# A change to a kernel

A Trainium2 kernel in raw Bass. Each change is traced through the code before it is run; then its result is given, and at the end why.

## The inputs

From the reference program:

~~~python
kernel_name = 'mk_flamingo_gated_d1_seqx_r4_957b65'
~~~

The reference program's inputs, by name, type and shape:

~~~text
x: float32 [4, 512, 512]
ctx_2048: float32 [4, 1601, 512]
g_xattn: float32 [1]
g_ffn: float32 [1]
L0_xattn_q_w: float32 [512, 512]
L0_xattn_q_b: float32 [512]
L0_xattn_k_w: float32 [512, 512]
L0_xattn_k_b: float32 [512]
L0_xattn_v_w: float32 [512, 512]
L0_xattn_v_b: float32 [512]
L0_xattn_k_img_w: float32 [512, 512]
L0_xattn_k_img_b: float32 [512]
L0_xattn_v_img_w: float32 [512, 512]
L0_xattn_v_img_b: float32 [512]
L0_xattn_o_w: float32 [512, 512]
L0_xattn_o_b: float32 [512]
L0_xattn_norm_q_w: float32 [512]
L0_xattn_norm_k_w: float32 [512]
L0_xattn_norm_k_img_w: float32 [512]
L0_ffn_w_gate: float32 [512, 8]
L0_ffn_w_gate_up: float32 [8, 512, 512]
L0_ffn_w_down: float32 [8, 256, 512]
L0_ffn_w_sh_gate_up: float32 [512, 2048]
L0_ffn_w_sh_down: float32 [1024, 512]
~~~

## The kernel

This version passes the check below. Parts that the changes do not touch are left out, as marked.

~~~python
import numpy as np
from contextlib import ExitStack
import concourse.bass as bass
from concourse import mybir
F32 = mybir.dt.float32
F32R = mybir.dt.float32r
U32 = mybir.dt.uint32
ACT = mybir.ActivationFunctionType
ALU = mybir.AluOpType
AX = mybir.AxisListType
NB = 4
D = 512
LQ = 512
NTXT, NIMG = 1344, 257
NK = NTXT + NIMG
NKP = NK + 1
NKT = 13
SCALE = 1.0 / float(np.sqrt(np.float32(32.0)))
NE = 8
class Queue:
    def __init__(self, eng, sem):
        self.eng, self.sem, self.n, self.seen = eng, sem, 0, {}
# ... lines 23 to 27 left out
    def do(self, fn, *waits, mark=True):
        self.wait(*waits)
        ins = fn(self.eng)
        if mark:
            ins.then_inc(self.sem, 1)
            self.n += 1
            return (self.sem, self.n)
        return None
    def dma(self, slot, fn, *waits):
        self.wait(*waits)
        fn(self.eng).then_inc(slot.sem, 16)
        slot.n += 16
        return (slot.sem, slot.n)
class Slot:
    def __init__(self, sem):
        self.sem, self.n = sem, 0
class Banks:
    def __init__(self, banks):
        self.banks, self.at, self.readers = banks, 0, [[] for _ in banks]
    def take(self):
        i = self.at % len(self.banks)
        self.at += 1
        r, self.readers[i] = self.readers[i], []
        return self.banks[i], i, r
    def read_by(self, i, handle):
        self.readers[i].append(handle)
def flamingo_program(nc, ap):
    ctx = ExitStack()
    with ctx:
        def sem(name):
            return ctx.enter_context(nc.semaphore(name))
        PE, DVE, ACTQ, POOL, SP = (Queue(e, sem(n)) for e, n in (
            (nc.tensor, "c_pe"), (nc.vector, "c_dve"), (nc.scalar, "c_act"), (nc.gpsimd, "c_pool"), (nc.sync, "c_sp")))
        slots = []
        def slot(name):
            slots.append(Slot(sem(name)))
            return slots[-1]
        def sb(stack, name, shape, dt):
            return stack.enter_context(nc.sbuf_tensor(name, shape, dt))
        ps = ctx.enter_context(nc.psum_tensor("ps", [128, 8, 512], F32))
        KHd = nc.dram_tensor("KHd", (NB, D, NKP), F32).ap()
        KLd = nc.dram_tensor("KLd", (NB, D, NKP), F32).ap()
        Vd = nc.dram_tensor("Vd", (NB, NK, D), F32).ap()
        QHd = nc.dram_tensor("QHd", (NB, D, LQ), F32).ap()
        QLd = nc.dram_tensor("QLd", (NB, D, LQ), F32).ap()
        def barrier():
            h = [(q.sem, q.n) for q in (PE, DVE, ACTQ, POOL) if q.n] + [(s.sem, s.n) for s in slots if s.n]
            for q in (PE, DVE, ACTQ, POOL, SP):
                q.wait(*h)
        def three(out, ah, al, bh, bl, first, last, *waits):
            PE.do(lambda e: e.matmul(out, ah, bh, start=first, stop=False), *waits, mark=False)
            PE.do(lambda e: e.matmul(out, ah, bl, start=False, stop=False), mark=False)
            return PE.do(lambda e: e.matmul(out, al, bh, start=False, stop=last), mark=last)
        ident = sb(ctx, "ident", [128, 128], F32)
        acc = sb(ctx, "acc", [128, 16, D], F32)
        tg = sb(ctx, "tg", [128, 2], F32)
        gin = sb(ctx, "gin", [128, 2], F32)
        st3 = sb(ctx, "st3", [128, 16, 12], F32)
        h_st3 = {}
        s_c = slot("s_c")
        h_id = SP.dma(s_c, lambda e: e.dma_start(ident[:], ap["ident"]))
        SP.dma(s_c, lambda e: e.dma_start(gin[:, 0:1], ap["g_xattn"].partition_broadcast(128)))
# ... lines 90 to 108 stand in the diff
        xn = sb(p1, "xn", [128, 2, D], F32)
        st = sb(p1, "st", [128, 8, 8], F32)
        bst = sb(p1, "bst", [128, 4, 6], F32)
        s_ob = slot("s_ob")
# ... lines 113 to 137 stand in the diff
            nonlocal nst
            r = nst % 8
            nst += 1
            a = ACTQ.do(lambda e: e.activation(junk[:rows], src, ACT.Square, accum_out=st[:rows, r, 0:1]),
                        row_wait, st_last[r], (ACTQ.sem, ACTQ.n))
            b_ = DVE.do(lambda e: e.tensor_scalar(st[:rows, r, 1:2], st[:rows, r, 0:1], 1.0 / D, 1e-6, ALU.mult, ALU.add), a)
            return r, ACTQ.do(lambda e: e.activation(st[:rows, r, 2:3], st[:rows, r, 1:2], ACT.Sqrt), b_)
        def rms_scale(src, rows, root, parts):
            r, c = root
            d = DVE.do(lambda e: e.reciprocal(st[:rows, r, 3:4], st[:rows, r, 2:3]), c)
            for p0, p1_, nw in parts:
# ... lines 149 to 155 stand in the diff
            bank, i, free = tr.take()
            for g in range(4):
                h = PE.do(lambda e, g=g: e.transpose(ps[:, bank, g * 128:g * 128 + rows], src[:, g * 128:g * 128 + 128], ident[:rows, :rows]),
                          src_wait, h_id, *free, mark=(g == 3))
            v = ps[:, bank, :].rearrange("p (g s) -> p g s", g=4)[:, :, 0:rows]
            a = ACTQ.do(lambda e: e.activation(hi, v, ACT.Copy), h, *dst_waits)
            d = DVE.do(lambda e: e.tensor_sub(lo, v, hi.bitcast(F32)), a, *dst_waits)
            tr.read_by(i, a)
            tr.read_by(i, d)
            return a, d, h
        xn_free = [None] * 2
        ch_free = [None] * 2
        q_pending = []
        q_done = []
        def finish_q(b, t, slot3, hnorm):
            s, c0 = (t // 2) % 2, 128 * (t % 2)
            a, d, ht = transposed(kf[:, slot3, :], 128, hnorm, sth[:, s, :, c0:c0 + 128], stl[:, s, :, c0:c0 + 128], st_free[s])
# ... lines 173 to 189 left out
        h_xn, h_xT, roots, scaled, h_q1 = {}, {}, {}, {}, {}
        KF = {}
        for i in range(-2, 18):
# ... lines 193 to 199 left out
            if 0 <= k < 16:
                xs = k % 2
                a, d, ht = transposed(xn[:, xs, :], 128, h_xn[k], ch[:, xs, :, 0:128], cl[:, xs, :, 0:128], [ch_free[xs]])
                xn_free[xs] = ht
                h_xT[k] = (a, d)
            k = i
            if 0 <= k < 16:
# ... lines 207 to 213 stand in the diff
                nkf += 1
                h = DVE.do(lambda e: e.tensor_tensor(kf[:, s3, :], ps[:, bank, :], bias[:, QB, :], ALU.add), hq, h_bias, kf_free[s3])
                mm.read_by(bi, h)
                roots[k] = rms_root(kf[:, s3, :], 128, h)
            k = i - 1
            if 0 <= k < 16:
                scaled[k] = rms_scale(kf[:, KF[k], :], 128, roots[k], [(0, 128, QNW)])
# ... lines 221 to 344 stand in the diff
        s_m2 = [slot(f"s_m2{i}") for i in range(2)]
        s_c2 = slot("s_c2")
        NG = 4 * NB
        kst_free = [[] for _ in range(2)]
# ... lines 349 to 357 stand in the diff
                return d[b, rows, :].rearrange("(j p) s -> p j s", p=32)
# ... lines 359 to 385 stand in the diff
            s = G % 2
            last = {}
            units = []
            for j in range(4):
                for qt in range(4):
                    for c, (c0, c1) in enumerate(CH):
                        def unit(qt=qt, j=j, c=c, c0=c0, c1=c1):
                            bank, i, free = ra.take()
                            h = PE.do(lambda e: e.matmul(ps[:, bank, 0:c1 - c0], Qst[s][0:96, j, 128 * qt:128 * qt + 128],
                                                         Kst[s][0:96, j, c0:c1], start=True, stop=True), h_k[G, j // 2], h_q[G], *free)
                            h = DVE.do(lambda e: e.reduce_max(mp[:, 4 * qt + j, c:c + 1], ps[:, bank, 0:c1 - c0], AX.X), h, last.get("mpfree"))
                            ra.read_by(i, h)
                            last["h"] = h
                            last["pe"] = (PE.sem, PE.n)
                        units.append(unit)
            hs = []
            def negated():
                a = DVE.do(lambda e: e.tensor_reduce(mx[:, :, 0], mp[:, :, 0:3], axis=AX.X, op=ALU.max), last["h"], mdone.get(("mn", G - 1)))
                b_ = DVE.do(lambda e: e.tensor_copy(mx[:, :, 1], mp[:, :, 3]), last["h"])
                for k in range(2):
                    c = DVE.do(lambda e, k=k: e.tensor_scalar(mn[:, :, 2 * k], mx[:, :, k], -1.0, None, ALU.mult), a, b_)
                    hs.append(DVE.do(lambda e, k=k: e.scalar_tensor_tensor(mn[:, :, 2 * k + 1], mx[:, :, k], -1.0, mn[:, :, 2 * k].bitcast(F32), ALU.mult, ALU.subtract), c))
            def rows_of_m():
                bank, i, free = ra.take()
                for qt in range(4):
                    h = PE.do(lambda e, qt=qt: e.transpose(ps[0:16, bank, 128 * qt:128 * qt + 128],
                                                           mn[:, 4 * qt:4 * qt + 4, :].bitcast(F32), ident[:]), *hs, *free, mark=(qt == 3))
                mdone[("mn", G)] = h
                h = DVE.do(lambda e: e.tensor_copy(mrow[:], ps[0:16, bank, :]), h, mdone.get(("row", G - 1)))
                ra.read_by(i, h)
                for j in range(4):
# ... lines 417 to 430 stand in the diff
        due = []
        def project(b, h6):
            for t in range(4):
                bank, i, free = ra.take()
                for kk in range(4):
                    h = three(ps[:, bank, :], aTh[:, kk, 128 * t:128 * t + 128], aTl[:, kk, 128 * t:128 * t + 128],
                              Woh[:, kk, :], Wol[:, kk, :], kk == 0, kk == 3, *h6, h_wos, *free)
# ... lines 438 to 453 left out
        for G in range(NG):
            b, g, s = G // 4, G % 4, G % 2
            units = []
            if G + 1 < NG:
                units, negated, rows = max_units(G + 1)
            pslot, hexp, p_used = {}, {}, {}
            nu = 0
            h_sacc = None
            def unit(n):
                nonlocal nu
                for _ in range(n):
# ... lines 465 to 480 stand in the diff
                for j in range(4):
                    h = PE.do(lambda e: e.matmul(ps[32 * j:32 * j + 32, bank, :], w(j), pt[p0:p1_, j, :], start=first, stop=last,
                                                 tile_position=(p0, 32 * j)), *waits, *(o_free if first else []), mark=(j == 3))
                return h
            def weigh(kt, p0, p1_, first, last):
                h = heads(6, lambda j: Vg[s][p0:p1_, kt, 32 * j:32 * j + 32], P[pslot[kt]], p0, p1_, first, last, h_v[G], *hexp[kt])
                p_used[kt] = h
# ... lines 488 to 493 left out
            def add_on_pool(kt):
# ... lines 495 to 498 left out
                x = P[pslot[ON_POOL[0]]] if i == 1 else sacc
                w = hexp[ON_POOL[0]] if i == 1 else [h_sacc]
                h_sacc = POOL.do(lambda e: e.tensor_tensor(sacc[:], x[:], P[pslot[kt]][:], ALU.add), *w, *hexp[kt], sacc_free)
                if i == 1:
                    p_free[pslot[ON_POOL[0]]].append(h_sacc)
                p_free[pslot[kt]].append(h_sacc)
            for kt in range(NKT):
# ... lines 506 to 516 stand in the diff
                    project(*due.pop())
# ... lines 518 to 536 stand in the diff
                        rows()
# ... lines 538 to 551 stand in the diff
            o_free = [h1, h3, h4]
            ot_free = h4
            h5 = DVE.do(lambda e: e.reciprocal(rr[:], pp[:]), h4)
            hc = POOL.do(lambda e: e.tensor_tensor(oi[:], oi[:], ot[:], ALU.add), h1, h3)
            hd = POOL.do(lambda e: e.tensor_tensor(oi[:], oi[:], rr[:], ALU.mult), hc, h5)
            ot_free = hd
# ... lines 558 to 563 stand in the diff
        barrier()
        p3 = ExitStack()
        xTh = sb(p3, "xTh", [128, 4, 2048], F32R)
# ... lines 567 to 577 stand in the diff
        xn3 = sb(p3, "xn3", [128, 2, D], F32)
        gtr = sb(p3, "gtr", [128, 4, NE], F32)
        gth = sb(p3, "gth", [128, 4, NE], F32R)
        gtl = sb(p3, "gtl", [128, 4, NE], F32R)
        iot = sb(p3, "iot", [128, NE], F32)
        cmb = sb(p3, "cmb", [128, 16, NE], F32)
        lg = sb(p3, "lg", [128, 16, NE], F32)
        lm = sb(p3, "lm", [128, 16, NE], F32)
        li = sb(p3, "li", [128, 16, NE], U32)
        wt = sb(p3, "wt", [128, 16, 8], F32)
# ... lines 588 to 591 left out
        h_gts = DVE.do(lambda e: e.tensor_sub(gtl[:], gtr[:], gth[:].bitcast(F32)), a)
        NX = 12
        raw3_free = []
        wx_free = [[], []]
        h_wx = {}
        def load_expert(x):
            nonlocal raw3_free
            s = ORDER.index(x) % 2
            if x < NE:
                h = SP.dma(s_gu, lambda e: e.dma_start(gur[0][:], ap["w_gate_up"][x].rearrange("(k p) f -> p k f", p=128)), *raw3_free)
                h = SP.dma(s_gu, lambda e: e.dma_start(dnr[0][:], ap["w_down"][x].rearrange("(k p) h -> p k h", p=128)))
            else:
                y = x - NE
                w = ap["w_sh_gate_up"].rearrange("(k p) f -> p k f", p=128)
# ... lines 606 to 615 stand in the diff
        a = DVE.do(lambda e: e.tensor_scalar(st3[:, :, 8], st3[:, :, 7], 1e-5, None, ALU.add), h_st3[15])
        c = ACTQ.do(lambda e: e.activation(st3[:, :, 9], st3[:, :, 8], ACT.Sqrt), a)
        h_rs = DVE.do(lambda e: e.reciprocal(st3[:, :, 10], st3[:, :, 9]), c)
        load_expert(ORDER[0])
        tr3 = Banks([5, 6])
        h_xt, xn3_free, h_xn3 = [], [None] * 2, {}
        def normed(k):
            xs = k % 2
            h_xn3[k] = DVE.do(lambda e: e.tensor_scalar(xn3[:, xs, :], acc[:, k, :], st3[:, k, 6:7], st3[:, k, 10:11], ALU.subtract, ALU.mult), h_rs, xn3_free[xs])
        normed(0)
        for k in range(16):
            xs = k % 2
            bank, i, free = tr3.take()
            for g in range(4):
                h = PE.do(lambda e: e.transpose(ps[:, bank, 128 * g:128 * g + 128], xn3[:, xs, 128 * g:128 * g + 128], ident[:]), h_xn3[k], *free, mark=(g == 3))
            xn3_free[xs] = h
            if k + 1 < 16:
                normed(k + 1)
            v = ps[:, bank, :].rearrange("p (g s) -> p g s", g=4)
            hi, lo = xTh[:, :, 128 * k:128 * k + 128], xTl[:, :, 128 * k:128 * k + 128]
            a = ACTQ.do(lambda e: e.activation(hi, v, ACT.Copy), h)
            d = DVE.do(lambda e: e.tensor_sub(lo, v, hi.bitcast(F32)), a)
# ... lines 638 to 656 stand in the diff
            a = DVE.do(lambda e: e.tensor_scalar(wt[:, :, 4], wt[:, :, 3], tg[:, 1:2], None, ALU.mult), a)
            a = DVE.do(lambda e: e.tensor_tensor(wt[:, :, 5], wt[:, :, 4], wt[:, :, 1], ALU.mult), a)
            a = DVE.do(lambda e: e.tensor_copy(wt[:, :, 6:8], li[:, :, 0:2]), a)
            for k in range(16):
                d = DVE.do(lambda e: e.tensor_scalar(lg[:, k, :], iot[:], wt[:, k, 7:8], wt[:, k, 5:6], ALU.is_equal, ALU.mult), a, h_gt)
                d = DVE.do(lambda e: e.tensor_scalar(cmb[:, k, :], iot[:], wt[:, k, 6:7], wt[:, k, 4:5], ALU.is_equal, ALU.mult), a)
# ... lines 663 to 665 left out
        for i, b_ in ((1, 0), (2, 1)):
# ... lines 667 to 672 left out
        def down(n, tb, s, hact):
            x, w = ORDER[n], n % 2
            for t in range(4):
                bank, i, free = dn3.take()
# ... lines 677 to 694 left out
        for n, x in enumerate(ORDER):
            w = n % 2
            for tb in range(4):
# ... lines 698 to 700 left out
                for f in range(2):
                    got = []
                    for half in range(2):
                        bank, i, free = up3.take()
                        c0 = 256 * half + 128 * f
# ... lines 706 to 729 left out
        SP.wait((s_out.sem, s_out.n))
        for s in slots:
            SP.wait((s.sem, s.n))
        p3.close()
def kernel(**inputs):
# ... lines 735 to 739 left out
    ctxT = np.ascontiguousarray(np.concatenate([c[:, NIMG:], c[:, :NIMG]], axis=1).transpose(0, 2, 1))
    ind = np.zeros((4, NKP), np.float32)
# ... lines 742 to 764 left out
~~~

## The check

Each version is built for the chip and then run in the instruction-level simulator with its race detector on. The run must end, and the outputs must be finite and agree with the reference within bounds. A version can fail by a data race, a semaphore race, a deadlock, NaN or inf, wrong values, a read of memory that it has not written, or a refusal by the build. The simulator fills memory that was never written with NaN and refuses most reads of bytes that still belong to an earlier tile. The race detector takes semaphore waits and drains, with what follows from them, as order. Queue order serves between TensorE's matmuls and transposes, except in the row-tile case below; on another engine it does not order a compute instruction's write after an earlier compute instruction's read, whatever the distance. It also counts as data races, when nothing orders them, two engines on one PSUM bank and 32-partition quadrant, reads included; two matmuls from different row tiles of one tiling mode into one bank and quadrant; and two Pool instructions in which different Q7 cores both read or both write the same 16 partitions, the cores being counted from each operand's start partition. A wait on an engine's compute instruction covers its earlier compute instructions. Most reads of SBUF or PSUM bytes last written under another tensor's name are refused, padding included.

## Change 1, to the kernel above

~~~diff
--- before.py
+++ after.py
@@ -90,19 +90,30 @@
         h_g = SP.dma(s_c, lambda e: e.dma_start(gin[:, 1:2], ap["g_ffn"].partition_broadcast(128)))
         h_id = h_g
         h_tg = ACTQ.do(lambda e: e.activation(tg[:], gin[:], ACT.Tanh), h_g)
+        Kst = [sb(ctx, "Kst0", [128, 4, NKP], F32R)]
+        Qst = [sb(ctx, "Qst0", [128, 4, LQ], F32R)]
+        kflat = Kst[0][:].rearrange("p a b -> p (a b)")
+        def in_kst0(at, k, n):
+            return kflat[:, at:at + k * n].rearrange("p (k n) -> p k n", k=k)
+        mp = sb(ctx, "mp", [128, 16, 4], F32)
+        mx = sb(ctx, "mx", [128, 16, 2], F32)
+        mn = sb(ctx, "mn", [128, 16, 4], F32R)
+        mrow = sb(ctx, "mrow", [16, LQ], F32R)
         p1 = ExitStack()
         bias = sb(p1, "bias", [128, 8, D], F32)
         QB, QNW, KB, KNW, VB, KIB, KINW, VIB = range(8)
-        Wh = sb(p1, "Wh", [128, 5, 4, D], F32R)
-        Wl = sb(p1, "Wl", [128, 5, 4, D], F32R)
-        wraw = sb(p1, "wraw", [128, 4, D], F32)
+        Whs = sb(p1, "Whs", [128, 4, 4, D], F32R)
+        Wls = sb(p1, "Wls", [128, 4, 4, D], F32R)
+        WQ, WK, WV, WKI, WVI = range(5)
+        Wh = [in_kst0(0, 4, D)] + [Whs[:, i] for i in range(4)]
+        Wl = [in_kst0(2048, 4, D)] + [Wls[:, i] for i in range(4)]
         raw = sb(p1, "raw", [128, 2, 4, 256], F32)
+        wraw = raw[:].rearrange("p a b c -> p (a b c)").rearrange("p (k o) -> p k o", k=4)
         ch = sb(p1, "ch", [128, 2, 4, 256], F32R)
         cl = sb(p1, "cl", [128, 2, 4, 256], F32R)
         kf = sb(p1, "kf", [128, 4, D], F32)
-        obb = sb(p1, "obb", [128, D], F32)
         lnst = sb(p1, "lnst", [128, 16, 4], F32)
-        vf = sb(p1, "vf", [128, 3, D], F32)
+        vf = sb(p1, "vf", [128, 2, D], F32)
         junk = sb(p1, "junk", [128, D], F32)
         sth = sb(p1, "sth", [128, 2, 4, 258], F32R)
         stl = sb(p1, "stl", [128, 2, 4, 258], F32R)
@@ -113,25 +124,25 @@
         s_b, s_x, s_x0, s_w = slot("s_b"), slot("s_x"), slot("s_x0"), slot("s_w")
         s_raw = [slot(f"s_raw{i}") for i in range(2)]
         s_st = [slot(f"s_st{i}") for i in range(2)]
-        s_v = [slot(f"s_v{i}") for i in range(3)]
+        s_v = [slot(f"s_v{i}") for i in range(2)]
         xv = ap["x"].rearrange("b (t p) d -> p (b t) d", p=128)
         h_x = [SP.dma(s_x0, lambda e: e.dma_start(acc[:, 0:4, :], xv[:, 0:4, :]))]
-        WQ, WK, WV, WKI, WVI = range(5)
         wsplit, wfree = {}, None
-        def load_w(w, name):
+        def fetch_w(name):
+            return SP.dma(s_w, lambda e: e.dma_start(wraw, ap[name].rearrange("(k p) o -> p k o", p=128)), wfree)
+        def split_w(w, h):
             nonlocal wfree
-            h = SP.dma(s_w, lambda e: e.dma_start(wraw[:], ap[name].rearrange("(k p) o -> p k o", p=128)), wfree)
-            hh = ACTQ.do(lambda e: e.activation(Wh[:, w], wraw[:], ACT.Copy), h)
-            hl = DVE.do(lambda e: e.tensor_sub(Wl[:, w], wraw[:], Wh[:, w].bitcast(F32)), h, hh)
-            wfree = hl
-            wsplit[w] = (hh, hl)
-        load_w(WQ, "q_wT")
+            hh = ACTQ.do(lambda e: e.activation(Wh[w], wraw, ACT.Copy), h)
+            wfree = DVE.do(lambda e: e.tensor_sub(Wl[w], wraw, Wh[w].bitcast(F32)), h, hh)
+            wsplit[w] = (hh, wfree)
+        split_w(WQ, fetch_w("q_wT"))
         names = ["q_b", "norm_q_w", "k_b", "norm_k_w", "v_b", "k_img_b", "norm_k_img_w", "v_img_b"]
         for i, n in enumerate(names):
             h_bias = SP.dma(s_b, lambda e: e.dma_start(bias[:, i, :], ap[n].partition_broadcast(128)))
         h_x += [SP.dma(s_x, lambda e: e.dma_start(acc[:, 4:16, :], xv[:, 4:16, :]))] * 3
         later_w = [(WK, "k_wT"), (WV, "v_wT"), (WKI, "k_img_wT"), (WVI, "v_img_wT")]
-        mm, tr = Banks(range(0, 6)), Banks(range(6, 8))
+        ra = Banks([0, 1])
+        mm, tr = Banks(range(2, 6)), Banks(range(6, 8))
         nst = 0
         st_last = [None] * 8
         def rms_root(src, rows, row_wait):
@@ -149,7 +160,7 @@
                 h = DVE.do(lambda e: e.scalar_tensor_tensor(src[p0:p1_], src[p0:p1_], st[p0:p1_, r, 3:4], bias[p0:p1_, nw, :], ALU.mult, ALU.mult), d)
             st_last[r] = h
             return h
-        kf_free, vf_free = [None] * 4, [None] * 3
+        kf_free, vf_free = [None] * 4, [None] * 2
         st_free = [[] for _ in range(2)]
         nkf = nvf = 0
         def transposed(src, rows, src_wait, hi, lo, dst_waits, extra=False):
@@ -207,7 +218,7 @@
                 xs = k % 2
                 bank, bi, free = mm.take()
                 for kk in range(4):
-                    hq = three(ps[:, bank, :], ch[:, xs, kk, 0:128], cl[:, xs, kk, 0:128], Wh[:, WQ, kk, :], Wl[:, WQ, kk, :],
+                    hq = three(ps[:, bank, :], ch[:, xs, kk, 0:128], cl[:, xs, kk, 0:128], Wh[WQ][:, kk, :], Wl[WQ][:, kk, :],
                                kk == 0, kk == 3, *h_xT[k], *wsplit[WQ], *free)
                 ch_free[xs] = hq
                 s3 = KF[k] = nkf % 4
@@ -221,124 +232,11 @@
             k = i - 2
             if 0 <= k < 16:
                 finish_q(k // 4, k % 4, KF[k], scaled[k])
-            if i in (2, 5, 8, 11):
-                load_w(*later_w.pop(0))
-        raw_free = [[] for _ in range(2)]
-        ctf = ap["ctxT"]
-        k_pending = []
-        nchunk = 0
-        def finish_k(b, c, j, rows, s, s3, hnorm, last, width):
-            c0 = 128 * j
-            a, d, ht = transposed(kf[:rows, s3, :], rows, hnorm, sth[:, s, :, c0:c0 + rows], stl[:, s, :, c0:c0 + rows], st_free[s])
-            kf_free[s3] = ht
-            k_done.extend([a, d])
-            if c == 6:
-                for q, dst in ((ACTQ, sth), (DVE, stl)):
-                    if q is ACTQ:
-                        k_done.append(q.do(lambda e, dst=dst: e.activation(dst[:, s, :, rows:rows + 1], dst[:, s, :, rows - 1:rows].bitcast(F32), ACT.Copy), a))
-                    else:
-                        k_done.append(q.do(lambda e, dst=dst: e.tensor_copy(dst[:, s, :, rows:rows + 1], dst[:, s, :, rows - 1:rows].bitcast(F32)), d))
-            if last:
-                for src, dst in ((sth, KHd), (stl, KLd)):
-                    st_free[s] = [SP.dma(s_st[s], lambda e, src=src, dst=dst: e.dma_start(
-                        dst[b].rearrange("(k p) s -> p k s", p=128)[:, :, 256 * c:256 * c + width],
-                        src[:, s, :, 0:width].bitcast(F32)), *k_done)]
-                k_done.clear()
-        k_done = []
-        chunks = [(b, c) for b in range(NB) for c in range(7)]
-        h_raw, h_split = {}, {}
-        def load_chunk(n):
-            (b, c), s = chunks[n], n % 2
-            w = 256 if c < 6 else 65
-            h_raw[n] = SP.dma(s_raw[s], lambda e: e.dma_start(
-                raw[:, s, :, 0:w], ctf[b].rearrange("(k p) s -> p k s", p=128)[:, :, 256 * c:256 * c + w]), *raw_free[s])
-        def split_chunk(n):
-            (b, c), s = chunks[n], n % 2
-            w = 256 if c < 6 else 65
-            hh = ACTQ.do(lambda e: e.activation(ch[:, s, :, 0:w], raw[:, s, :, 0:w], ACT.Copy), h_raw[n], ch_free[s])
-            hl = POOL.do(lambda e: e.tensor_tensor(cl[:, s, :, 0:w], raw[:, s, :, 0:w], ch[:, s, :, 0:w].bitcast(F32), ALU.subtract), h_raw[n], hh, ch_free[s])
-            raw_free[s] = [hh, hl]
-            h_split[n] = (hh, hl)
-        h_xb = []
-        h_ob = SP.dma(s_ob, lambda e: e.dma_start(obb[:], ap["o_b"].partition_broadcast(128)))
-        load_chunk(0)
-        load_chunk(1)
-        split_chunk(0)
-        for b in range(NB):
-            for c in range(7):
-                n = 256 if c < 6 else 65
-                s = nchunk % 2
-                hh, hl = h_split[nchunk]
-                if nchunk + 1 < len(chunks):
-                    split_chunk(nchunk + 1)
-                if nchunk + 2 < len(chunks):
-                    load_chunk(nchunk + 2)
-                nchunk += 1
-                for j in range(2 if c < 6 else 1):
-                    rows = 128 if c < 6 else 65
-                    t = 2 * c + j
-                    if t < 10:
-                        parts = [(0, 128, WK, WV, KB, KNW, VB)]
-                    elif t == 10:
-                        parts = [(0, 64, WK, WV, KB, KNW, VB), (64, 128, WKI, WVI, KIB, KINW, VIB)]
-                    else:
-                        parts = [(0, rows, WKI, WVI, KIB, KINW, VIB)]
-                    s3 = nkf % 4
-                    nkf += 1
-                    hk = []
-                    for p0, p1_, wk, wv, kb, knw, vb in parts:
-                        bank, i, free = mm.take()
-                        for kk in range(4):
-                            hm = three(ps[:rows, bank, :], ch[:, s, kk, 128 * j:128 * j + rows], cl[:, s, kk, 128 * j:128 * j + rows],
-                                       Wh[:, wk, kk, :], Wl[:, wk, kk, :], kk == 0, kk == 3, hh, hl, *wsplit[wk], *free)
-                        h = DVE.do(lambda e, s3=s3, bank=bank, p0=p0, p1_=p1_, kb=kb: e.tensor_tensor(
-                            kf[p0:p1_, s3, :], ps[p0:p1_, bank, :], bias[p0:p1_, kb, :], ALU.add), hm, kf_free[s3])
-                        mm.read_by(i, h)
-                        hk.append(h)
-                    hn = rms_scale(kf[:rows, s3, :], rows, rms_root(kf[:rows, s3, :], rows, hk[-1]), [(p[0], p[1], p[5]) for p in parts])
-                    if k_pending:
-                        finish_k(*k_pending.pop())
-                    sv = nvf % 3
-                    nvf += 1
-                    for p0, p1_, wk, wv, kb, knw, vb in parts:
-                        bank, i, free = mm.take()
-                        for kk in range(4):
-                            hm = three(ps[:rows, bank, :], ch[:, s, kk, 128 * j:128 * j + rows], cl[:, s, kk, 128 * j:128 * j + rows],
-                                       Wh[:, wv, kk, :], Wl[:, wv, kk, :], kk == 0, kk == 3, *wsplit[wv], *free)
-                        h = DVE.do(lambda e, sv=sv, bank=bank, p0=p0, p1_=p1_, vb=vb: e.tensor_tensor(
-                            vf[p0:p1_, sv, :], ps[p0:p1_, bank, :], bias[p0:p1_, vb, :], ALU.add), hm, vf_free[sv])
-                        mm.read_by(i, h)
-                    vf_free[sv] = SP.dma(s_v[sv], lambda e, b=b, t=t, rows=rows, sv=sv: e.dma_start(
-                        Vd[b, 128 * t:128 * t + rows, :], vf[:rows, sv, :]), h)
-                    ch_free[s] = hm
-                    k_pending.append((b, c, j, rows, s, s3, hn, j == 1 or c == 6, n if c < 6 else 66))
-                    if t < 4:
-                        k = 4 * b + t
-                        h_xb.append(DVE.do(lambda e: e.scalar_tensor_tensor(acc[:, k, :], obb[:], tg[:, 0:1], acc[:, k, :], ALU.mult, ALU.add), h_ob, h_tg, *h_xn.values()))
-        finish_k(*k_pending.pop())
-        p1.close()
-        barrier()
-        p2 = ExitStack()
-        Kst = [sb(p2, f"Kst{i}", [128, 4, NKP], F32R) for i in range(2)]
-        Qst = [sb(p2, f"Qst{i}", [128, 4, LQ], F32R) for i in range(2)]
-        Vg = [sb(p2, f"Vg{i}", [128, NKT, 128], F32) for i in range(2)]
-        P = [sb(p2, f"P{i}", [128, 4, LQ], F32) for i in range(4)]
-        sacc = sb(p2, "sacc", [128, 4, LQ], F32)
-        aTh = sb(p2, "aTh", [128, 4, LQ], F32R)
-        aTl = sb(p2, "aTl", [128, 4, LQ], F32R)
-        Woh = sb(p2, "Woh", [128, 4, D], F32R)
-        Wol = sb(p2, "Wol", [128, 4, D], F32R)
-        woraw = P[1]
-        rt = sb(p2, "rt", [128, D], F32)
-        ot = sb(p2, "ot", [128, D], F32)
-        oi = sb(p2, "oi", [128, D], F32)
-        rr = sb(p2, "rr", [128, D], F32)
-        pp = sb(p2, "pp", [128, D], F32)
-        ones = sb(p2, "ones", [128, 32], F32)
-        mp = sb(p2, "mp", [128, 16, 4], F32)
-        mx = sb(p2, "mx", [128, 16, 2], F32)
-        mn = sb(p2, "mn", [128, 16, 4], F32R)
-        mrow = sb(p2, "mrow", [16, LQ], F32R)
+            if i >= 0 and i % 3 == 0 and later_w:
+                w_on_way = (later_w[0][0], fetch_w(later_w.pop(0)[1]))
+            if i > 0 and i % 3 == 2 and w_on_way:
+                split_w(*w_on_way)
+                w_on_way = None
         s_k2 = [[slot(f"s_k2{i}{j}") for j in range(2)] for i in range(2)]
         s_q2 = [slot(f"s_q2{i}") for i in range(2)]
         s_v2 = [slot(f"s_v2{i}") for i in range(2)]
@@ -349,9 +247,7 @@
         qst_free = [[] for _ in range(2)]
         vg_free = [[] for _ in range(2)]
         h_k, h_q, h_v = {}, {}, {}
-        indf = P[0][96:100].rearrange("p a b -> p (a b)")[:, 0:NKP]
-        h_ind = SP.dma(s_c2, lambda e: e.dma_start(indf, ap["ind"]))
-        def load_group(G):
+        def load_group(G, *waits):
             b, g, s = G // 4, G % 4, G % 2
             rows = slice(128 * g, 128 * g + 128)
             def head_rows(d):
@@ -359,27 +255,17 @@
             def load_k(jp):
                 for p0, d in ((0, KHd), (32, KHd), (64, KLd)):
                     h_k[G, jp] = SP.dma(s_k2[s][jp], lambda e: e.dma_start(
-                        Kst[s][p0:p0 + 32, 2 * jp:2 * jp + 2, :].bitcast(F32), head_rows(d)[:, 2 * jp:2 * jp + 2, :]), *kst_free[s])
+                        Kst[s][p0:p0 + 32, 2 * jp:2 * jp + 2, :].bitcast(F32), head_rows(d)[:, 2 * jp:2 * jp + 2, :]), *kst_free[s], *waits)
             load_k(0)
             for p0, d in ((0, QHd), (32, QLd), (64, QHd)):
-                h_q[G] = SP.dma(s_q2[s], lambda e: e.dma_start(Qst[s][p0:p0 + 32].bitcast(F32), head_rows(d)), *qst_free[s])
+                h_q[G] = SP.dma(s_q2[s], lambda e: e.dma_start(Qst[s][p0:p0 + 32].bitcast(F32), head_rows(d)), *qst_free[s], *waits)
             load_k(1)
+        def load_values(G):
+            b, g, s = G // 4, G % 4, G % 2
+            rows = slice(128 * g, 128 * g + 128)
             SP.dma(s_v2[s], lambda e: e.dma_start(
                 Vg[s][:, 0:12, :], Vd[b, 0:1536, rows].rearrange("(t p) d -> p t d", p=128)), *vg_free[s])
             h_v[G] = SP.dma(s_v2[s], lambda e: e.dma_start(Vg[s][0:65, 12, :], Vd[b, 1536:NK, rows]))
-        load_group(0)
-        h_wo = SP.dma(s_c2, lambda e: e.dma_start(woraw[:], ap["o_wT"].rearrange("(k p) o -> p k o", p=128)))
-        h_ind = h_wo
-        load_group(1)
-        h_ones = DVE.do(lambda e: e.memset(ones[:], 1.0))
-        hi_ = []
-        for s in range(2):
-            for j in range(4):
-                hi_.append(ACTQ.do(lambda e, s=s, j=j: e.activation(Kst[s][96:100, j, :], indf, ACT.Copy), h_ind))
-        h_indk = hi_[-1]
-        a = ACTQ.do(lambda e: e.activation(Woh[:], woraw[:], ACT.Copy), h_wo)
-        h_wos = DVE.do(lambda e: e.tensor_sub(Wol[:], woraw[:], Woh[:].bitcast(F32)), a)
-        ra, rb = Banks([0, 1]), Banks([2, 4])
         CH = [(0, 512), (512, 1024), (1024, NTXT), (NTXT, NKP)]
         mdone = {}
         def max_units(G):
@@ -417,14 +303,153 @@
                     mdone[G] = SP.dma(s_m2[s], lambda e, j=j: e.dma_start(Qst[s][96:100, j, :].bitcast(F32), mrow[4 * j:4 * j + 4, :].bitcast(F32)), h, *qst_free[s])
                 mdone[("row", G)] = mdone[G]
             return units, negated, rows_of_m
+        raw_free = [[wfree], [wfree]]
+        ctf = ap["ctxT"]
+        k_pending = []
+        nchunk = 0
+        def finish_k(b, c, j, rows, s, s3, hnorm, last, width):
+            c0 = 128 * j
+            a, d, ht = transposed(kf[:rows, s3, :], rows, hnorm, sth[:, s, :, c0:c0 + rows], stl[:, s, :, c0:c0 + rows], st_free[s])
+            kf_free[s3] = ht
+            k_done.extend([a, d])
+            if c == 6:
+                for q, dst in ((ACTQ, sth), (DVE, stl)):
+                    if q is ACTQ:
+                        k_done.append(q.do(lambda e, dst=dst: e.activation(dst[:, s, :, rows:rows + 1], dst[:, s, :, rows - 1:rows].bitcast(F32), ACT.Copy), a))
+                    else:
+                        k_done.append(q.do(lambda e, dst=dst: e.tensor_copy(dst[:, s, :, rows:rows + 1], dst[:, s, :, rows - 1:rows].bitcast(F32)), d))
+            if last:
+                for src, dst in ((sth, KHd), (stl, KLd)):
+                    st_free[s] = [SP.dma(s_st[s], lambda e, src=src, dst=dst: e.dma_start(
+                        dst[b].rearrange("(k p) s -> p k s", p=128)[:, :, 256 * c:256 * c + width],
+                        src[:, s, :, 0:width].bitcast(F32)), *k_done)]
+                k_done.clear()
+        k_done = []
+        units0, rows0_due = [], False
+        chunks = [(b, c) for b in range(NB) for c in range(7)]
+        h_raw, h_split = {}, {}
+        def load_chunk(n):
+            (b, c), s = chunks[n], n % 2
+            w = 256 if c < 6 else 65
+            h_raw[n] = SP.dma(s_raw[s], lambda e: e.dma_start(
+                raw[:, s, :, 0:w], ctf[b].rearrange("(k p) s -> p k s", p=128)[:, :, 256 * c:256 * c + w]), *raw_free[s])
+        def split_chunk(n):
+            (b, c), s = chunks[n], n % 2
+            w = 256 if c < 6 else 65
+            hh = ACTQ.do(lambda e: e.activation(ch[:, s, :, 0:w], raw[:, s, :, 0:w], ACT.Copy), h_raw[n], ch_free[s])
+            hl = POOL.do(lambda e: e.tensor_tensor(cl[:, s, :, 0:w], raw[:, s, :, 0:w], ch[:, s, :, 0:w].bitcast(F32), ALU.subtract), h_raw[n], hh, ch_free[s])
+            raw_free[s] = [hh, hl]
+            h_split[n] = (hh, hl)
+        h_xb = []
+        obb = bias[:, QB, :]
+        h_ob = SP.dma(s_ob, lambda e: e.dma_start(obb, ap["o_b"].partition_broadcast(128)), scaled[15])
+        load_chunk(0)
+        load_chunk(1)
+        split_chunk(0)
+        for b in range(NB):
+            for c in range(7):
+                n = 256 if c < 6 else 65
+                s = nchunk % 2
+                if (b, c) == (1, 1):
+                    load_group(0, *[(q.sem, q.n) for q in s_st])
+                    units0, negated0, rows0 = max_units(0)
+                hh, hl = h_split[nchunk]
+                if nchunk + 1 < len(chunks):
+                    split_chunk(nchunk + 1)
+                if nchunk + 2 < len(chunks):
+                    load_chunk(nchunk + 2)
+                nchunk += 1
+                for j in range(2 if c < 6 else 1):
+                    rows = 128 if c < 6 else 65
+                    t = 2 * c + j
+                    if t < 10:
+                        parts = [(0, 128, WK, WV, KB, KNW, VB)]
+                    elif t == 10:
+                        parts = [(0, 64, WK, WV, KB, KNW, VB), (64, 128, WKI, WVI, KIB, KINW, VIB)]
+                    else:
+                        parts = [(0, rows, WKI, WVI, KIB, KINW, VIB)]
+                    s3 = nkf % 4
+                    nkf += 1
+                    hk = []
+                    for p0, p1_, wk, wv, kb, knw, vb in parts:
+                        bank, i, free = mm.take()
+                        for kk in range(4):
+                            hm = three(ps[:rows, bank, :], ch[:, s, kk, 128 * j:128 * j + rows], cl[:, s, kk, 128 * j:128 * j + rows],
+                                       Wh[wk][:, kk, :], Wl[wk][:, kk, :], kk == 0, kk == 3, hh, hl, *wsplit[wk], *free)
+                        h = DVE.do(lambda e, s3=s3, bank=bank, p0=p0, p1_=p1_, kb=kb: e.tensor_tensor(
+                            kf[p0:p1_, s3, :], ps[p0:p1_, bank, :], bias[p0:p1_, kb, :], ALU.add), hm, kf_free[s3])
+                        mm.read_by(i, h)
+                        hk.append(h)
+                    hn = rms_scale(kf[:rows, s3, :], rows, rms_root(kf[:rows, s3, :], rows, hk[-1]), [(p[0], p[1], p[5]) for p in parts])
+                    if k_pending:
+                        finish_k(*k_pending.pop())
+                    sv = nvf % 2
+                    nvf += 1
+                    for p0, p1_, wk, wv, kb, knw, vb in parts:
+                        bank, i, free = mm.take()
+                        for kk in range(4):
+                            hm = three(ps[:rows, bank, :], ch[:, s, kk, 128 * j:128 * j + rows], cl[:, s, kk, 128 * j:128 * j + rows],
+                                       Wh[wv][:, kk, :], Wl[wv][:, kk, :], kk == 0, kk == 3, *wsplit[wv], *free)
+                        h = DVE.do(lambda e, sv=sv, bank=bank, p0=p0, p1_=p1_, vb=vb: e.tensor_tensor(
+                            vf[p0:p1_, sv, :], ps[p0:p1_, bank, :], bias[p0:p1_, vb, :], ALU.add), hm, vf_free[sv])
+                        mm.read_by(i, h)
+                    vf_free[sv] = SP.dma(s_v[sv], lambda e, b=b, t=t, rows=rows, sv=sv: e.dma_start(
+                        Vd[b, 128 * t:128 * t + rows, :], vf[:rows, sv, :]), h)
+                    ch_free[s] = hm
+                    k_pending.append((b, c, j, rows, s, s3, hn, j == 1 or c == 6, n if c < 6 else 66))
+                    if units0:
+                        for _ in range(2):
+                            units0.pop(0)()
+                        if not units0:
+                            negated0()
+                            rows0_due = True
+                    elif rows0_due:
+                        rows0()
+                        rows0_due = False
+                    if t < 4:
+                        k = 4 * b + t
+                        h_xb.append(DVE.do(lambda e: e.scalar_tensor_tensor(acc[:, k, :], obb, tg[:, 0:1], acc[:, k, :], ALU.mult, ALU.add), h_ob, h_tg, *h_xn.values()))
+        finish_k(*k_pending.pop())
+        p1.close()
+        barrier()
+        p2 = ExitStack()
+        Kst.append(sb(p2, "Kst1", [128, 4, NKP], F32R))
+        Qst.append(sb(p2, "Qst1", [128, 4, LQ], F32R))
+        Vg = [sb(p2, f"Vg{i}", [128, NKT, 128], F32) for i in range(2)]
+        P = [sb(p2, f"P{i}", [128, 4, LQ], F32) for i in range(4)]
+        sacc = sb(p2, "sacc", [128, 4, LQ], F32)
+        aTh = sb(p2, "aTh", [128, 4, LQ], F32R)
+        aTl = sb(p2, "aTl", [128, 4, LQ], F32R)
+        Woh = sb(p2, "Woh", [128, 4, D], F32R)
+        Wol = sb(p2, "Wol", [128, 4, D], F32R)
+        woraw = P[1]
+        rt = sb(p2, "rt", [128, D], F32)
+        ot = sb(p2, "ot", [128, D], F32)
+        oi = sb(p2, "oi", [128, D], F32)
+        rr = sb(p2, "rr", [128, D], F32)
+        pp = sb(p2, "pp", [128, D], F32)
+        ones = sb(p2, "ones", [128, 32], F32)
+        load_values(0)
+        indf = P[0][96:100].rearrange("p a b -> p (a b)")[:, 0:NKP]
+        SP.dma(s_c2, lambda e: e.dma_start(indf, ap["ind"]))
+        h_wo = SP.dma(s_c2, lambda e: e.dma_start(woraw[:], ap["o_wT"].rearrange("(k p) o -> p k o", p=128)))
+        h_ind = h_wo
+        load_group(1)
+        load_values(1)
+        h_ones = DVE.do(lambda e: e.memset(ones[:], 1.0))
+        hi_ = []
+        for s in range(2):
+            for j in range(4):
+                hi_.append(ACTQ.do(lambda e, s=s, j=j: e.activation(Kst[s][96:100, j, :], indf, ACT.Copy), h_ind))
+        h_indk = hi_[-1]
+        a = ACTQ.do(lambda e: e.activation(Woh[:], woraw[:], ACT.Copy), h_wo)
+        h_wos = DVE.do(lambda e: e.tensor_sub(Wol[:], woraw[:], Woh[:].bitcast(F32)), a)
+        rb = Banks([2, 3, 4])
+        ra.banks.append(5)
+        ra.readers.append([])
         p_free = [[] for _ in range(4)]
         npt = 0
         o_free = []
-        units, negated, rows = max_units(0)
-        for u in units:
-            u()
-        negated()
-        rows()
         a_free = []
         sacc_free, ot_free = None, None
         ON_POOL = (0, 1, 2, 4, 5, 7, 8)
@@ -465,16 +490,15 @@
                     if nu < len(units):
                         units[nu]()
                         nu += 1
-            def scores(kt, pr):
+            def scores(kt, j):
                 m = 128 if kt < 12 else 65
                 pt = P[pslot[kt]]
                 bank, i, free = rb.take()
-                for jj in range(2):
-                    j = 2 * pr + jj
-                    h = PE.do(lambda e: e.matmul(ps[:m, bank + jj, :], Kst[s][0:100, j, 128 * kt:128 * kt + m], Qst[s][0:100, j, :],
-                                                 start=True, stop=True), h_k[G, pr], h_q[G], h_indk, mdone[G], *free, mark=(jj == 1))
-                h = ACTQ.do(lambda e: e.activation(pt[:m, 2 * pr:2 * pr + 2, :], ps[:m, bank:bank + 2, :], ACT.Exp, scale=SCALE),
-                            h, *p_free[pslot[kt]])
+                h = PE.do(lambda e: e.matmul(ps[:m, bank, :], Kst[s][0:100, j, 128 * kt:128 * kt + m], Qst[s][0:100, j, :],
+                                             start=True, stop=True), h_k[G, j // 2], h_q[G], h_indk, mdone[G], *free)
+                if kt == 12 and j == 3:
+                    kst_free[s] = qst_free[s] = [h]
+                h = ACTQ.do(lambda e: e.activation(pt[:m, j, :], ps[:m, bank, :], ACT.Exp, scale=SCALE), h, *p_free[pslot[kt]])
                 rb.read_by(i, h)
                 hexp[kt].append(h)
             def heads(bank, w, pt, p0, p1_, first, last, *waits):
@@ -506,11 +530,10 @@
                 pslot[kt] = npt % 4
                 npt += 1
                 hexp[kt] = []
-                nun = 0 if kt < 2 else 6 if kt < 11 else 7
-                scores(kt, 0)
-                unit(min(nun, 2))
-                scores(kt, 1)
-                unit(min(max(nun - 2, 0), 2))
+                n = 1 if kt >= 2 else 0
+                for j in range(4):
+                    scores(kt, j)
+                    unit(n)
                 if kt == 3 and norm_due:
                     normalised()
                 if kt == 5 and due:
@@ -518,19 +541,26 @@
                 if 1 <= kt <= 10:
                     p = kt - 1
                     weigh(p, 0, 128, p == 0, False)
-                    unit(min(max(nun - 4, 0), 2))
+                    unit(n)
                     if p in ON_POOL:
                         add_on_pool(p)
+                        unit(n if kt % 2 else 0)
                     else:
                         total(p, 0, 128, p == 3, False)
+                        unit(2 * n)
                 elif kt == 11:
                     weigh(10, 0, 64, False, True)
+                    unit(2)
                     total(10, 0, 64, False, False)
+                    unit(2)
                     h = heads(7, lambda j: ones[:, :], sacc, 0, 128, False, True, h_sacc)
                     sacc_free = h
                     h1 = ACTQ.do(lambda e: e.activation(ot[:], ps[:, 6, :], ACT.Copy), h, ot_free)
                     h2 = ACTQ.do(lambda e: e.activation(rt[:], ps[:, 7, :], ACT.Copy), h, ot_free)
                     o_free = [h1, h2]
+                    if units:
+                        unit(64)
+                        negated()
                 elif kt == 12:
                     weigh(10, 64, 128, True, False)
                     if units:
@@ -538,14 +568,9 @@
                     total(10, 64, 128, True, False)
                     weigh(11, 0, 128, False, False)
                     total(11, 0, 128, False, False)
-                unit(max(nun - 6, 0))
-                if kt == 11 and units:
-                    unit(64)
-                    negated()
-            kst_last = (PE.sem, PE.n)
             weigh(12, 0, 65, False, True)
             h = total(12, 0, 65, False, True)
-            kst_free[s] = qst_free[s] = vg_free[s] = [h]
+            vg_free[s] = [h]
             h1 = DVE.do(lambda e: e.tensor_tensor(oi[:], ps[:, 6, :], rt[:], ALU.mult), h, h2, *h6)
             h3 = DVE.do(lambda e: e.tensor_tensor(ot[:], ot[:], ps[:, 7, :], ALU.mult), h, h2)
             h4 = DVE.do(lambda e: e.tensor_tensor(pp[:], rt[:], ps[:, 7, :], ALU.mult), h, h2)
@@ -558,6 +583,7 @@
             norm_due.append((G, hd))
             if G + 2 < NG:
                 load_group(G + 2)
+                load_values(G + 2)
         normalised()
         project(*due.pop())
         p2.close()
@@ -567,11 +593,11 @@
         xTl = sb(p3, "xTl", [128, 4, 2048], F32R)
         gur = [sb(p3, f"gur{i}", [128, 4, 512], F32) for i in range(1)]
         dnr = [sb(p3, f"dnr{i}", [128, 2, 512], F32) for i in range(1)]
-        guh = [sb(p3, f"guh{i}", [128, 4, 512], F32R) for i in range(2)]
-        gul = [sb(p3, f"gul{i}", [128, 4, 512], F32R) for i in range(2)]
-        dnh = [sb(p3, f"dnh{i}", [128, 2, 512], F32R) for i in range(2)]
-        dnl = [sb(p3, f"dnl{i}", [128, 2, 512], F32R) for i in range(2)]
-        ah = [sb(p3, f"ah{i}", [128, 2, 512], F32R) for i in range(2)]
+        guh = [in_kst0(0, 4, 512), sb(p3, "guh1", [128, 4, 512], F32R)]
+        gul = [in_kst0(2048, 4, 512), sb(p3, "gul1", [128, 4, 512], F32R)]
+        dnh = [in_kst0(4096, 2, 512), sb(p3, "dnh1", [128, 2, 512], F32R)]
+        dnl = [in_kst0(5120, 2, 512), sb(p3, "dnl1", [128, 2, 512], F32R)]
+        ah = [Qst[0][:, 0:2, :], Qst[0][:, 2:4, :]]
         al = [sb(p3, f"al{i}", [128, 2, 512], F32R) for i in range(2)]
         sg = sb(p3, "sg", [128, 2, 512], F32)
         af = sb(p3, "af", [128, 2, 512], F32)
@@ -606,10 +632,11 @@
                 SP.dma(s_gu, lambda e: e.dma_start(gur[0][:, :, 0:256], w[:, :, 256 * y:256 * y + 256]), *raw3_free)
                 SP.dma(s_gu, lambda e: e.dma_start(gur[0][:, :, 256:512], w[:, :, 1024 + 256 * y:1280 + 256 * y]))
                 h = SP.dma(s_gu, lambda e: e.dma_start(dnr[0][:], ap["w_sh_down"][256 * y:256 * y + 256, :].rearrange("(k p) h -> p k h", p=128)))
-            a = ACTQ.do(lambda e: e.activation(guh[s][:], gur[0][:], ACT.Copy), h, *wx_free[s])
-            b_ = ACTQ.do(lambda e: e.activation(dnh[s][:], dnr[0][:], ACT.Copy), h)
-            c = POOL.do(lambda e: e.tensor_tensor(gul[s][:], gur[0][:], guh[s][:].bitcast(F32), ALU.subtract), a, *wx_free[s])
-            d = POOL.do(lambda e: e.tensor_tensor(dnl[s][:], dnr[0][:], dnh[s][:].bitcast(F32), ALU.subtract), b_)
+            a = ACTQ.do(lambda e: e.activation(guh[s][:, :, :], gur[0][:], ACT.Copy), h, *wx_free[s])
+            b_ = ACTQ.do(lambda e: e.activation(dnh[s][:, :, :], dnr[0][:], ACT.Copy), h)
+            lo = DVE if x == ORDER[0] else POOL
+            c = lo.do(lambda e: e.tensor_tensor(gul[s][:, :, :], gur[0][:], guh[s][:, :, :].bitcast(F32), ALU.subtract), a, *wx_free[s])
+            d = lo.do(lambda e: e.tensor_tensor(dnl[s][:, :, :], dnr[0][:], dnh[s][:, :, :].bitcast(F32), ALU.subtract), b_)
             raw3_free = [a, b_, c, d]
             h_wx[x] = [a, b_, c, d]
         ORDER = [8, 9, 10, 11] + list(range(NE))
@@ -638,19 +665,19 @@
             tr3.read_by(i, a)
             tr3.read_by(i, d)
             h_xt.append((a, d))
-        lg3 = Banks([7])
-        h_li = {}
+        h_lg = []
         def route(k):
-            bank, i, free = lg3.take()
             for kk in range(4):
-                h = three(ps[:, bank, 0:NE], xTh[:, kk, 128 * k:128 * k + 128], xTl[:, kk, 128 * k:128 * k + 128],
-                          gth[:, kk, :], gtl[:, kk, :], kk == 0, kk == 3, *h_xt[k], h_gts, *free)
-            d = DVE.do(lambda e: e.tensor_copy(lg[:, k, :], ps[:, bank, 0:NE]), h)
-            lg3.read_by(i, d)
-            d = DVE.do(lambda e: e.max(lm[:, k, :], lg[:, k, :]), d)
-            h_li[k] = DVE.do(lambda e: e.max_index(li[:, k, :], lm[:, k, :], lg[:, k, :]), d)
+                h = three(ps[:, 7, NE * k:NE * k + NE], xTh[:, kk, 128 * k:128 * k + 128], xTl[:, kk, 128 * k:128 * k + 128],
+                          gth[:, kk, :], gtl[:, kk, :], kk == 0, kk == 3, *h_xt[k], h_gts)
+            h_lg.append(h)
         def combine_weights():
-            a = DVE.do(lambda e: e.tensor_sub(wt[:, :, 0], lm[:, :, 1], lm[:, :, 0]), h_li[15])
+            a = DVE.do(lambda e: e.tensor_copy(lg[:].rearrange("p k n -> p (k n)"), ps[:, 7, 0:16 * NE]), h_lg[-1])
+            for k in range(16):
+                m = DVE.do(lambda e: e.max(lm[:, k, :], lg[:, k, :]), a)
+            for k in range(16):
+                m = DVE.do(lambda e: e.max_index(li[:, k, :], lm[:, k, :], lg[:, k, :]), m)
+            a = DVE.do(lambda e: e.tensor_sub(wt[:, :, 0], lm[:, :, 1], lm[:, :, 0]), m)
             c = ACTQ.do(lambda e: e.activation(wt[:, :, 1], wt[:, :, 0], ACT.Exp), a)
             a = DVE.do(lambda e: e.tensor_scalar(wt[:, :, 2], wt[:, :, 1], 1.0, None, ALU.add), c)
             a = DVE.do(lambda e: e.reciprocal(wt[:, :, 3], wt[:, :, 2]), a)
~~~

### Trace

**Step 1. The diff in order.**
- Hunk 1: Kst0, Qst0, mp, mx, mn and mrow move to `ctx`. The WQ halves go into Kst0 bytes, Whs/Wls hold four weights, `wraw` views `raw`, obb is dropped, and vf goes 3→2.
- Hunk 2: `load_w` splits into `fetch_w`/`split_w`. s_v has 2 slots; ra is banks 0-1 and mm is 2-5.
- Hunks 3-4: vf_free has 2 entries; Wh/Wl become lists.
- Hunk 5: weights are fetched at i%3==0 and split at i%3==2. The chunk code and phase 2 allocations move down.
- Hunks 6-8: `load_group` takes waits and `load_values` is separate. Group 0's load and maxima run inside phase 1. obb becomes `bias[:, QB, :]`; rb is [2,3,4] and ra gains bank 5.
- Hunks 9-13: scores go one head per bank; kst_free and qst_free come from the last score matmul; units are redistributed.
- Hunks 14-16: phase 3 reuses Kst0/Qst0, the first expert's low halves go to DVE, and routing logits gather in bank 7.

**Step 2. Phase 1 space, in bytes per partition.** `ctx`: 512 + 32768 + 16 + 768 + 25632 + 8192 + 640 + 2048 = 70576. p1: bias 16384, Whs/Wls 65536, raw/ch/cl/kf 32768, lnst 256, vf 4096, junk 2048, sth/stl 16512, xn 4096, st/bst 352, in all 142048. The total is 212624, against the roughly 208 KiB (212992) that the Trainium skill's SBUF page leaves after descriptor scratch. Rounding tg and gin to 32 bytes adds 48. It fits narrowly. Phase 3's printed tensors come to about 196 KB.

**Step 3. Kst0 views.** The row is 4*1602 = 6408 elements. The WQ views end at 4096; the phase 3 views end at 4096+1024 = 5120 and 5120+1024 = 6144. All are inside, and all bytes carry the name Kst0.

**Step 4. Weight fetches.** At i=0 WK is fetched and at i=2 split; then 3/5, 6/8, 9/11. At i=-1 the `i > 0` test fails first, and at i=14 `w_on_way` is None. Each fetch waits `wfree`, a DVE subtraction that itself waited for the ACT copy. The chunk loads into the same `raw` wait `raw_free = [[wfree], [wfree]]`, built after the last split. Both readers are covered.

**Step 5. obb over QB.** The DMA waits `scaled[15]`, a DVE result later than all sixteen `bias[:, QB, :]` additions. Closed.

**Step 6. Does `load_group(0)` overwrite WQ or read unstored K?** At (1,1) the pending item is (1,0,j=1). The item (0,6) was finished during (1,0,j=0), so all batch 0 K stores are issued. The waits `(q.sem, q.n) for q in s_st` take full counts. Those stores wait for ACT/DVE results that waited for PE transposes later than every Q matmul, so the reads of WQ are over. The semaphore for the QHd stores sits in lines left out. The needed stores were issued earlier on SP, so no cycle forms.

**Step 7. Maxima in phase 1.** There are 64 units at two a tile, so 32 tiles: 11 in b=1, 13 in b=2, 8 in b=3. `negated0()` comes at b=3, t=7 and `rows0()` at t=8, before the end. Banks 0 and 1 belong to ra only. `mrow` goes to Qst0 partitions 96-99, while units read 0-95. No overlap.

**Step 8. Phase 2 setup: what ordered it before?** The buffers P[0] and P[1] double as staging: `indf = P[0][96:100]...` and `woraw = P[1]`. Their readers are the ACT copies up to `h_indk`, then `a = ACTQ.do(... activation(Woh[:], woraw[:], ACT.Copy), h_wo)`, then `h_wos = DVE.do(... tensor_sub(Wol[:], woraw[:], ...), a)`. Formerly `max_units(0)` ran after `h_wos` on DVE. Its maxima fed `negated()`, `rows()` and `mdone[0]`, and each score matmul waits `mdone[G]`. So the first exp was behind `h_wos`. That chain now ends in phase 1, before the barrier.

**Step 9. Is P[0] safe?** The first exp waits a score matmul that waits `h_indk`, the last reader of `indf`. Yes.

**Step 10. Is P[1] safe at kt=1?** `pslot[1]` is 1, since `npt` starts at 0. The exp is `ACTQ.do(... activation(pt[:m, j, :], ...), h, *p_free[pslot[kt]])`, and `p_free = [[] for _ in range(4)]` gives nothing for slot 1. Its `h` waits `h_k[0,0]`, `h_q[0]`, `h_indk`, `mdone[0]` and the rb readers.
- In kt=0 j=0,1,2 take banks 2,3,4 and j=3 takes bank 2 again, waiting for the ACT exp of j=0. In kt=1 j=0 takes bank 3 and waits for another ACT exp.
- The rb readers are all ACT. A wait on an exp covers the earlier ACT read `a`, so the ACT reader of P[1] is ordered.
- The DVE reader is not. `h_indk` is ACT, `mdone[0]` is an SP DMA from phase 1, and the K/Q loads wait nothing on post-barrier DVE.

**Step 11. Could another instruction carry DVE progress into that exp?** For kt=0 and 1, `n = 1 if kt >= 2 else 0` gives no units. `weigh(0)` follows all four kt=1 scores. `project` has `h_wos`, but it needs `due`, which is empty in the first group. The barrier precedes the woraw load. No printed wait joins `h_wos` to the exp. The subtraction covers 2048 fp32 elements on DVE after `a`, while ACT goes on independently. ACT's write of P[1] and DVE's read of it are therefore unordered.

**Step 12. The remaining scores changes.** `kst_free[s] = qst_free[s] = [h]` takes the last score matmul of the group, after every earlier read of Kst[s] and Qst[s]. `vg_free` still takes the last total. At kt=11 `unit(64)` drains the rest before `negated()`. These hold.

**Step 13. Phase 3.** `barrier()` separates phase 2's Kst0 and Qst0 use. In routing, each `start=True` clears flags in bank 7 only after the preceding four-step group is finished, so sums stay whole. One copy reads all 128 columns, waiting for the last PE handle. The first expert's DVE writes reach later users through `h_wx`.

**Step 14. Weighing.** Space is tight but adds up, and the early group 0 load is covered. The missing order in step 10 holds on every schedule as a lack of happens-before: moving the first maxima removed the only path from `h_wos` to the exp that overwrites P[1]. The race detector should report ACT's write against DVE's read at the start of phase 2. Wrong Wol values might follow, but the race is met first.

Verdict before the run: it fails with a data race (chance of passing: 4 in 100).

### Result

The version failed with a data race.

~~~text
RaceCondition: Single-core race (core 0)
WRITE(P1) without proper synchronization with prior op READ(P1) which is DVE instruction #574, but this WRITE is only synchronized with DVE instructions through #572.
Prior Instruction I-4748 : DVE TensorTensor wait:S[c_act]>=271 out=[dt.float32r@Wol_set:[[2048, 128], [1, 2048]]] in=[dt.float32@P1_set:[[2048, 128], [1, 2048]], dt.float32@Woh_set:[[2048, 128], [1, 2048]]] op=AluOpType.subtract  update:S[c_dve]++1
Current Instruction I-4766 : ACT Activation wait:S[c_pe]>=282 out=[dt.float32@P1_set:[[2048, 128], [1, 512]]] in=[dt.float32@ps_set+1536:[[4096, 128], [1, 512]], 0, 0.1767766983220412, 0] func=ActivationFunctionType.Exp  update:S[c_act]++1
~~~

## Trying a fix

Step 10 found it, and step 8 the lost chain: DVE #574 is the `h_wos` subtraction, the write is kt=1, j=0 (`ps_set+1536`, bank 3), synchronized only through #572. Slot 1's first writer needs `h_wos`; seeding `p_free` supplies it. `P[0]` has only ACT readers.

~~~diff
--- before.py
+++ after.py
@@ -448,5 +448,5 @@
         ra.banks.append(5)
         ra.readers.append([])
-        p_free = [[] for _ in range(4)]
+        p_free = [[], [h_wos], [], []]
         npt = 0
         o_free = []
~~~

The first exp into `P[1]` now waits for the subtraction that reads it. `h_wos` waits only for an ACT copy issued earlier, so no cycle forms, and no buffer or semaphore is added. Later matmuls that wait for kt=1 exps also inherit the `ones` memset. The remaining risk is a second fault hidden behind this one, in the new group loop, in the reuse of Kst0 and Qst0, or in left-out lines. The printed waits there appear closed. Chance of passing: 87 in 100.

The patched version passed the check.

The run confirms that `[h_wos]` in slot 1 ends the reported race; the patched version was not run on a chip. It is a cure: the exp now waits for the subtraction to finish reading `P[1]`. It gives up that overlap and no part of the change. "`P[0]` has only ACT readers" holds for its staging use only: PE and Pool read it later, through `weigh` and `add_on_pool`.

## Why change 1 failed

The check's rule decides: only waits and drains, with what follows from them, order two engines. The Trainium skill's overview also has engines run in parallel unless a semaphore joins them. Before the change, step 8's chain through the first maxima protected the staging buffer. By the skill's timings the subtraction takes about 2.3 µs, while four exps come first and the overlapping columns are read first: an overwrite needs DVE to fall behind, which no wait prevents.

The trace in hindsight. Step 10 decided it, with step 11 ruling out any other path. Recounted: 70576 + 142048 = 212624 bytes, view ends 4096, 5120 and 6144, 32 tiles split 11, 13 and 8, and 16*8 = 128 logit columns all hold. Step 6 left the semaphore of the QHd stores to lines left out. The patched version changes only `p_free`, so its pass settles the doubts on space, the early `load_group(0)`, bank 7 routing and reuse of Kst0 as far as the simulator goes.

To carry over. When work is moved ahead of a barrier, list which later writes it used to hold back: a buffer used first as staging needs its last staging reader on each engine ordered before its first overwrite, by a wait or drain of its own or by what follows from others, as `h_indk` does for `P[0]`.
